# A change to a kernel

A Trainium2 kernel in raw Bass. Each change is traced through the code before it is run; then its result is given, and at the end why.

## The inputs

The reference program's inputs, by name, type and shape:

~~~text
L0_attn_x: float32 [4, 2048, 512]
L0_attn_ln_g: float32 [512]
L0_attn_ln_b: float32 [512]
L0_attn_W_qkv: float32 [512, 1536]
L0_attn_b_qkv: float32 [1536]
L0_attn_W_gate: float32 [512, 512]
L0_attn_b_gate: float32 [512]
L0_attn_W_proj: float32 [512, 512]
L0_attn_b_proj: float32 [512]
L0_ffn_U1: float32 [512, 128]
L0_ffn_V1: float32 [128, 2048]
L0_ffn_b1: float32 [2048]
L0_ffn_U2: float32 [2048, 128]
L0_ffn_V2: float32 [128, 512]
L0_ffn_b2: float32 [512]
~~~

## The kernel

This version passes the check below. Parts that the changes do not touch are left out, as marked.

~~~python
import concourse.bass as bass
from concourse import mybir
from contextlib import ExitStack
F32 = mybir.dt.float32
F32R = mybir.dt.float32r
ALU = mybir.AluOpType
ACT = mybir.ActivationFunctionType
AX = mybir.AxisListType
P = 128
BATCHES = 4
SEQ = 2048
DM = 512
HEAD = 32
DFF = 2048
RANK = 128
KT = DM // P
HPG = P // HEAD
FT = DFF // P
PAIRS = FT // 2
CHUNKS = BATCHES * SEQ // P
POSITIONS = SEQ // P
GROUP = 2 * P
GROUPS = CHUNKS // 2
EPS = 1e-5
NH = DM // HEAD
class Chunk:
    def __init__(self, p, off):
        self.p, self.off = p, off
        self.slot = off % 4
        self.half = off % 2
        m = 4 * p + off if isinstance(p, int) else None
        self.exists = m is None or 0 <= m < CHUNKS
        self.first = m is not None and m < BATCHES
        self.row = (p + off // 4) * P
    def done(self, per=1, i=1):
        return self.p * (4 * per) + (per * self.off + i)
    def dmas(self):
        return self.p * 16 + 16 * (self.off // 4 + 1)
class Group:
    def __init__(self, p, off):
        self.p, self.off = p, off
        g = 2 * p + off if isinstance(p, int) else None
        self.exists = g is None or 0 <= g < GROUPS
    def done(self, per=1, i=1):
        return self.p * (2 * per) + (per * self.off + i)
    def chunk(self, a):
        return Chunk(self.p, 2 * self.off + a)
def wait(eng, sem, value):
    if isinstance(value, int) and value <= 0:
        return
    eng.wait_ge(sem, value)
def is_last(p):
    return isinstance(p, int) and p == POSITIONS
def steps(step):
    for p in range(POSITIONS + 1):
        for b in range(BATCHES):
            step(p, b)
def block_kernel(nc, x, ln_g, ln_b, w_qkv, b_qkv, w_gate, b_gate, w_proj, b_proj,
                 u1, v1, b1, u2, v2, b2, out, carry_dram):
    ctx = ExitStack()
    with ctx:
        def sb(name, shape, dt=F32):
            return ctx.enter_context(nc.sbuf_tensor(name, shape, dt))
        def sb_over(name, over, shape, dt):
            with nc.sbuf_tensor(name, shape, F32) as first:
                pass
            return first, sb(over, shape, dt)
        def sem(name):
            return ctx.enter_context(nc.semaphore(name))
# ... lines 70 to 75 left out
        GATE, KEY, QUERY, VALUE = range(4)
# ... lines 77 to 80 left out
        b1_cols, g_cols, lnb_cols = cols[:, 0:FT], cols[:, FT:FT + KT], cols[:, FT + KT:FT + 2 * KT]
        causal_r = sb("causal", [P, P], F32R)
        causal = causal_r[:, :].bitcast(F32)
        ident = sb("ident", [P, P])
        minus_half, eps_col = sb("minus_half", [P, 1]), sb("eps_col", [P, 1])
        xs = sb("xs", [P, 4, DM])
        x1s = sb("x1s", [P, 4, DM])
        zs = sb("zs", [P, DM])
        gate = sb("gate", [P, DM])
        keys = sb("keys", [P, 2, DM])
        values = sb("values", [P, 2, DM])
        queries = sb("queries", [P, DM])
        key_hi, key_lo = sb("key_hi", [P, DM], F32R), sb("key_lo", [P, DM], F32R)
        key_sums = sb("key_sums", [P, DM])
        vector_rows = gate[0:FT + 2 * KT, 0:P]
        stats, moments = sb("stats", [P, 4, 6]), sb("moments", [P, 4, 2])
        small = sb("small", [P, 4, 6])
        stats1, moments1 = sb("stats1", [P, 6]), sb("moments1", [P, 2])
        small1 = sb("small1", [P, 2])
        gate_sum, gate_scale = sb("gate_sum", [P, 1]), sb("gate_scale", [P, 2])
        den = sb("den", [P, 3, NH])
        zt_hi, zt_lo = sb("zt_hi", [P, KT, P], F32R), sb("zt_lo", [P, KT, P], F32R)
        query_t, key_t = sb("query_t", [P, KT, P]), sb("key_t", [P, KT, P])
# ... lines 104 to 112 left out
        def bank(name):
            return ctx.enter_context(nc.psum_tensor(name, [P, DM], F32))
        ps_a = bank("ps_a")
        ps_b = bank("ps_b")
        ps_t = bank("ps_t")
        ps_c = bank("ps_c")
        ps_d = bank("ps_d")
        ps_h = [bank("ps_h0"), bank("ps_h1")]
        ps_q = bank("ps_q")
        ps_scores = [ps_c, ps_d, ps_t, ps_a]
        names = """vectors_turned cols_ready stage_hi stage_lo stage_bias consts_pool state_zero
            biases late_biases vectors wide bias_ready
            x_stats x_small z_ready xb_ready tz_done zt_hi_ready zt_ready
            gate_done gate_evac gate_sig gate_scale_ready
            key_done key_steps key_ready key_hi_ready key_lo_ready
            query_done query_steps value_done value_ready
            sums_done den_steps tk_done key_t_ready tq_done query_t_ready
            scores_done probs_ready state_done state_ready ot_done ot_hi_ready ot_ready
            y_done x1_steps x1_small z1_ready x1b_ready tx_done x1t_hi_ready x1t_ready
            p_done pt_hi_ready pt_ready h_done h_full_ready h_hi_ready h_lo_ready
            qacc_done qt_hi_ready qt_ready result_done result_ready carry_in""".split()
        s = {n: sem(n) for n in names}
        x_in = [sem(f"x_in{i}") for i in range(4)]
        stored = [sem(f"stored{i}") for i in range(4)]
        carry_out = [sem(f"carry_out{i}") for i in range(4)]
        stage_in = [sem(f"stage_in{i}") for i in range(6)]
        wq_v = w_qkv.rearrange("(k p) n -> k p n", p=P)
        wg_v = w_gate.rearrange("(k p) n -> k p n", p=P)
        tiles = [(wg_v[k, :, :], wx_hi[:, k, GATE, :], wx_lo[:, k, GATE, :], None, None) for k in range(KT)]
        for group, third in ((KEY, 1), (QUERY, 0), (VALUE, 2)):
# ... lines 143 to 146 left out
        flat = "p k n -> p (k n)"
# ... lines 148 to 158 left out
        FIRST = 4 * KT
        early_tiles = range(FIRST, FIRST + 3)
        late_tiles = [range(FIRST + 3, FIRST + 9), range(FIRST + 9, FIRST + 12), range(FIRST + 12, len(tiles))]
        def stage(t):
            i = t % 6
            return x1s[:, i, :] if i < 4 else h_full[:, i - 4, :]
# ... lines 165 to 169 left out
        def _(sp):
            def load_x(c):
                if not c.exists:
                    return
                wait(sp, s["x1_steps"], Chunk(c.p, c.off - 4).done(3, 1))
                sp.dma_start(xs[:, c.slot, :], x[c.slot, bass.ds(c.row, P), :]).then_inc(x_in[c.slot], 16)
            def store(c):
                sp.wait_ge(s["result_ready"], c.done())
                sp.dma_start(out[c.slot, bass.ds(c.row, P), :], x1s[:, c.slot, :]).then_inc(stored[c.slot], 16)
            at = 0
            for v, k in ((b1, FT), (ln_g, KT), (ln_b, KT)):
                sp.dma_start(vector_rows[at:at + k, :], v.rearrange("(k p) -> k p", p=P))\
                    .then_inc(s["vectors"], 16)
                at += k
            def load_tiles(ts):
                for t in ts:
                    src, slot = tiles[t][0], stage(t)
                    if t >= 6:
                        sp.wait_ge(s["stage_lo"], t - 5)
                        used = sum(w <= t - 6 for w in with_bias)
                        if used:
                            sp.wait_ge(s["stage_bias"], used)
                    dst = slot if len(src.shape) == 2 else slot.rearrange("p (k n) -> p k n", k=src.shape[1])
                    sp.dma_start(dst, src).then_inc(stage_in[t % 6], 16)
            load_x(Chunk(0, 0))
            load_tiles(range(8))
            load_x(Chunk(0, 1))
            load_tiles(range(8, FIRST))
            load_x(Chunk(0, 2))
            load_tiles(range(FIRST, FIRST + 6))
            def step(p, b):
                if isinstance(p, int) and 4 * p + b < 2:
                    load_tiles((range(FIRST + 6, FIRST + 9), range(FIRST + 9, len(tiles)))[b])
                if b % 2:
                    g = Group(p, (b - 5) // 2)
                    for a in range(2):
                        if g.exists:
                            store(g.chunk(a))
                c = Chunk(p, b)
                if c.exists:
                    sp.wait_ge(s["den_steps"], c.done(6, 2))
                    sp.dma_start(carry_dram[c.slot:c.slot + 1, :], key_sums[P - 1:P, :])\
                        .then_inc(carry_out[c.slot], 16)
                after = Chunk(p, b + 1)
                if after.exists and not after.first:
                    sp.wait_ge(carry_out[c.slot], c.dmas())
                    sp.dma_start(key_sums[:, :], carry_dram[after.slot:after.slot + 1, :].broadcast_to([P, DM]))\
                        .then_inc(s["carry_in"], 16)
                load_x(Chunk(p, b + 3))
# ... lines 219 to 223 left out
        def _(pool):
            E = nc.gpsimd
            E.memset(causal, 1.0).then_inc(s["consts_pool"], 1)
            E.memset(ident[:, :], 0.0).then_inc(s["consts_pool"], 1)
            E.memset(minus_half[:, :], -0.5).then_inc(s["consts_pool"], 1)
            E.memset(eps_col[:, :], EPS).then_inc(s["consts_pool"], 1)
            E.memset(probs[:, 0, :], 1.0).then_inc(s["consts_pool"], 1)
            pool.wait_ge(s["consts_pool"], 5)
            E.affine_select(out=causal_r[:, :], in_=causal, compare_op=ALU.is_ge, fill=0.0, base=0,
                            pattern=[[1, P]], channel_multiplier=-1).then_inc(s["consts_pool"], 1)
            E.affine_select(out=ident[:, :], in_=ident[:, :], compare_op=ALU.not_equal, fill=1.0, base=0,
                            pattern=[[-1, P]], channel_multiplier=1).then_inc(s["consts_pool"], 1)
            pool.wait_ge(s["cols_ready"], 1)
            for k in range(KT):
                E.tensor_scalar(lnb_wide[:, k, :], lnb_wide[:, k, :], lnb_cols[:, k:k + 1], 0.0,
                                ALU.mult, ALU.add).then_inc(s["wide"], 1)
            def tiny(out_, a, b, op, sem_):
                E.tensor_tensor(out_, a, b, op).then_inc(sem_, 1)
            def small_stats(c):
                if not c.exists:
                    return
                var, r, done = moments[:, c.slot, 1:2], small[:, c.slot, :], s["x_small"]
                pool.wait_ge(s["x_stats"], c.done(2, 2))
                wait(pool, s["value_ready"], Chunk(c.p, c.off - 4).done())
                tiny(r[:, 0:1], var, eps_col[:, :], ALU.add, done)
                pool.wait_ge(done, c.done(6, 1))
                tiny(r[:, 1:2], r[:, 0:1], minus_half[:, :], ALU.pow, done)
                pool.wait_ge(done, c.done(6, 2))
                tiny(r[:, 2:3], r[:, 1:2], r[:, 1:2], ALU.mult, done)
                pool.wait_ge(done, c.done(6, 3))
                tiny(r[:, 3:4], r[:, 2:3], var, ALU.mult, done)
                pool.wait_ge(done, c.done(6, 4))
                tiny(r[:, 5:6], r[:, 3:4], eps_col[:, :], ALU.add, done)
                pool.wait_ge(done, c.done(6, 5))
                tiny(r[:, 4:5], r[:, 5:6], minus_half[:, :], ALU.pow, done)
            def add_bias(c):
                if c.exists:
                    pool.wait_ge(s["z_ready"], c.done())
                    E.tensor_tensor(xs[:, c.slot, :], xs[:, c.slot, :], bias_proj[:, :], ALU.add)\
                        .then_inc(s["xb_ready"], 1)
            pool.wait_ge(s["consts_pool"], 7)
            small_stats(Chunk(0, 0))
            small_stats(Chunk(0, 1))
            pool.wait_ge(s["late_biases"], 16 * 2)
            add_bias(Chunk(0, 0))
            def h_tail(g, i):
                pool.wait_ge(s["h_hi_ready"], g.done(PAIRS, i + 1))
                E.tensor_tensor(h_lo[:, i % 2, :], h_full[:, i % 2, :], h_hi[:, i % 2, :].bitcast(F32),
                                ALU.subtract).then_inc(s["h_lo_ready"], 1)
            def step(p, b):
                n, c, d = Chunk(p, b), Chunk(p, b - 1), Chunk(p, b - 2)
                ffn = Group(p, (b - 3) // 2) if b % 2 else Group(p, (b - 4) // 2)
                pairs = range(4) if b % 2 else range(4, 8)
                if d.exists:
                    pool.wait_ge(s["z1_ready"], d.done())
                    E.tensor_tensor(x1s[:, d.slot, :], x1s[:, d.slot, :], bias_out[:, :], ALU.add)\
                        .then_inc(s["x1b_ready"], 1)
                if ffn.exists and b % 2 == 0 and not is_last(p):
                    h_tail(ffn, pairs[0])
                if n.exists:
                    eps_wide = eps_col[:, :].broadcast_to([P, DM])
                    pool.wait_ge(s["key_steps"], n.done(3, 3))
                    E.tensor_tensor(keys[:, n.half, :], keys[:, n.half, :], eps_wide, ALU.add)\
                        .then_inc(s["key_ready"], 1)
                if ffn.exists and not is_last(p):
                    if b % 2:
                        h_tail(ffn, pairs[0])
                    h_tail(ffn, pairs[1])
                add_bias(Chunk(p, b + 1))
                if n.exists:
                    pool.wait_ge(s["key_hi_ready"], n.done())
                    E.tensor_tensor(key_lo[:, :], keys[:, n.half, :], key_hi[:, :].bitcast(F32),
                                    ALU.subtract).then_inc(s["key_lo_ready"], 1)
                if ffn.exists and not is_last(p):
                    h_tail(ffn, pairs[2])
                    h_tail(ffn, pairs[3])
                if c.exists:
                    pool.wait_ge(s["x1_steps"], c.done(3, 3))
                    wait(pool, s["z1_ready"], d.done())
                    tiny(small1[:, 0:1], moments1[:, 1:2], eps_col[:, :], ALU.add, s["x1_small"])
                    pool.wait_ge(s["x1_small"], c.done(2, 1))
                    tiny(small1[:, 1:2], small1[:, 0:1], minus_half[:, :], ALU.pow, s["x1_small"])
                small_stats(Chunk(p, b + 2))
            steps(step)
        @block.scalar
        def _(act):
            E = nc.scalar
            act.dma_start(bias[:, GATE, :], b_gate.rearrange("(a n) -> a n", a=1).broadcast_to([P, DM]))\
                .then_inc(s["biases"], 16)
            act.wait_ge(s["vectors_turned"], 1)
            E.activation(cols[:, :], ps_q[:, 0:FT + 2 * KT], ACT.Copy).then_inc(s["cols_ready"], 1)
            act.wait_ge(s["cols_ready"], 1)
            def z_head(c):
                if c.exists:
                    act.wait_ge(s["tz_done"], c.done())
                    E.activation(zt_hi[:, :, :].rearrange(flat), ps_t[:, :], ACT.Copy)\
                        .then_inc(s["zt_hi_ready"], 1)
            def tile_heads(ts):
                for t in ts:
                    _, hi, _, k, _ = tiles[t]
                    act.wait_ge(stage_in[t % 6], 16 * (t // 6 + 1))
                    scale = 1.0 if k is None else g_cols[:, k:k + 1]
                    E.activation(hi, stage(t), ACT.Copy, scale=scale).then_inc(s["stage_hi"], 1)
            tile_heads(range(KT))
            z_head(Chunk(0, 0))
            tile_heads(range(KT, 6))
            b_row = b_qkv.rearrange("(a n) -> a n", a=1)
            for group, third in ((KEY, 1), (QUERY, 0), (VALUE, 2)):
                act.dma_start(bias[:, group, :], b_row[:, third * DM:(third + 1) * DM].broadcast_to([P, DM]))\
                    .then_inc(s["biases"], 16)
            tile_heads(range(6, FIRST))
            act.dma_start(bias_proj[:, :], b_proj.rearrange("(a n) -> a n", a=1).broadcast_to([P, DM]))\
                .then_inc(s["late_biases"], 16)
            act.dma_start(bias_out[:, :], b2.rearrange("(a n) -> a n", a=1).broadcast_to([P, DM]))\
                .then_inc(s["late_biases"], 16)
            def gelu(g, i):
                act.wait_ge(s["h_done"], g.done(PAIRS, i + 1))
                for a in range(2):
                    last = E.activation(h_full[:, i % 2, a * GROUP:(a + 1) * GROUP],
                                        ps_h[i % 2][:, a * GROUP:(a + 1) * GROUP], ACT.Gelu_apprx_tanh,
                                        bias=b1_cols[:, 2 * i + a:2 * i + a + 1])
                last.then_inc(s["h_full_ready"], 1)
            def step(p, b):
                n, c, d = Chunk(p, b), Chunk(p, b - 1), Chunk(p, b - 2)
                ffn = Group(p, (b - 3) // 2) if b % 2 else Group(p, (b - 4) // 2)
                pairs = range(4) if b % 2 else range(4, 8)
                if c.exists:
                    act.wait_ge(s["tq_done"], c.done())
                    E.activation(query_t[:, :, :].rearrange(flat), ps_t[:, :], ACT.Copy)\
                        .then_inc(s["query_t_ready"], 1)
                if n.exists:
                    act.wait_ge(s["gate_evac"], n.done())
                    E.activation(gate[:, :], gate[:, :], ACT.Sigmoid, accum_out=gate_sum[:, :])\
                        .then_inc(s["gate_sig"], 1)
                if isinstance(p, int) and 4 * p + b == 0:
                    tile_heads(early_tiles)
                if d.exists:
                    act.wait_ge(s["tx_done"], d.done())
                    E.activation(x1t_hi[:, :, d.half * P:(d.half + 1) * P],
                                 ps_t[:, :].rearrange("p (k n) -> p k n", k=KT), ACT.Copy)\
                        .then_inc(s["x1t_hi_ready"], 1)
                if c.exists:
                    act.wait_ge(s["tk_done"], c.done())
                    E.activation(key_t[:, :, :].rearrange(flat), ps_t[:, :], ACT.Copy)\
                        .then_inc(s["key_t_ready"], 1)
                if b % 2 and ffn.exists:
                    act.wait_ge(s["p_done"], ffn.done())
                    E.activation(pt_hi[:, :], ps_c[:, 0:GROUP], ACT.Copy).then_inc(s["pt_hi_ready"], 1)
                if ffn.exists and b % 2 == 0:
                    gelu(ffn, pairs[0])
                if ffn.exists and b % 2:
                    gelu(ffn, pairs[0])
                if ffn.exists:
                    gelu(ffn, pairs[1])
                if n.exists:
                    act.wait_ge(s["key_ready"], n.done())
                    E.activation(key_hi[:, :], keys[:, n.half, :], ACT.Copy).then_inc(s["key_hi_ready"], 1)
                if ffn.exists:
                    gelu(ffn, pairs[2])
                if c.exists:
                    act.wait_ge(s["ot_done"], c.done())
                    E.activation(ot_hi[:, :, :].rearrange(flat), ps_b[:, :], ACT.Copy)\
                        .then_inc(s["ot_hi_ready"], 1)
                z_head(Chunk(p, b + 1))
                if ffn.exists:
                    gelu(ffn, pairs[3])
                    if b % 2 == 0:
                        act.wait_ge(s["qacc_done"], ffn.done())
                        E.activation(qt_hi[:, :], ps_q[:, 0:GROUP], ACT.Copy).then_inc(s["qt_hi_ready"], 1)
                if isinstance(p, int) and 4 * p + b < 3:
                    tile_heads(late_tiles[b])
            steps(step)
        @block.vector
        def _(dve):
            E = nc.vector
            def x_stats_wait(c):
                if c.exists:
                    dve.wait_ge(x_in[c.slot], c.dmas())
                    wait(dve, s["x_small"], Chunk(c.p, c.off - 4).done(6, 6))
            def x_stats(c):
                if c.exists:
                    E.bn_stats(stats[:, c.slot, :], xs[:, c.slot, :]).then_inc(s["x_stats"], 1)
            def x_moments(c):
                if c.exists:
                    E.bn_aggr(moments[:, c.slot, :], stats[:, c.slot, :]).then_inc(s["x_stats"], 1)
            def x_norm(c):
                if c.exists:
                    dve.wait_ge(s["x_small"], c.done(6, 2))
                    before = Chunk(c.p, c.off - 3)
                    if before.exists:
                        dve.wait_ge(s["tx_done"], before.done())
                    E.tensor_scalar(zs[:, :], xs[:, c.slot, :], moments[:, c.slot, 0:1], small[:, c.slot, 1:2],
                                    ALU.subtract, ALU.mult).then_inc(s["z_ready"], 1)
            E.memset(state_bd[:, :, :, :].rearrange("p b k n -> p (b k n)"), 0.0).then_inc(s["state_zero"], 1)
            def first_stats(m):
                x_stats_wait(Chunk(0, m))
                x_stats(Chunk(0, m))
                dve.wait_ge(s["x_stats"], 2 * m + 1)
                x_moments(Chunk(0, m))
            first_stats(0)
            x_norm(Chunk(0, 0))
            dve.wait_ge(s["cols_ready"], 1)
            def z_tail(c):
                if c.exists:
                    dve.wait_ge(s["zt_hi_ready"], c.done())
                    E.tensor_tensor(zt_lo[:, :, :].rearrange(flat), ps_t[:, :],
                                    zt_hi[:, :, :].rearrange(flat).bitcast(F32), ALU.subtract)\
                        .then_inc(s["zt_ready"], 1)
            def tile_tails(ts):
                for t in ts:
                    _, hi, lo, k, _ = tiles[t]
                    dve.wait_ge(s["stage_hi"], t + 1)
                    if k is None:
                        E.tensor_tensor(lo, stage(t), hi.bitcast(F32), ALU.subtract)\
                            .then_inc(s["stage_lo"], 1)
                    else:
                        E.scalar_tensor_tensor(out=lo, in0=stage(t), scalar=g_cols[:, k:k + 1],
                                               in1=hi.bitcast(F32), op0=ALU.mult, op1=ALU.subtract)\
                            .then_inc(s["stage_lo"], 1)
            tile_tails(range(KT))
            z_tail(Chunk(0, 0))
            tile_tails(range(KT, 10))
            first_stats(1)
            tile_tails(range(10, FIRST))
            dve.wait_ge(s["biases"], 16 * 4)
            for i, group in enumerate(bias_order):
                dve.wait_ge(s["stage_bias"], KT * (i + 1))
                ps = bias_banks[i]
# ... lines 452 to 454 left out
            def squared_relu(n, done, chain, ps, group, dst, between=lambda: None):
                dve.wait_ge(done, n.done())
                E.scalar_tensor_tensor(out=dst, in0=ps[:, :], scalar=small[:, n.slot, 4:5],
                                       in1=bias[:, group, :], op0=ALU.mult, op1=ALU.add).then_inc(chain, 1)
                dve.wait_ge(chain, n.done(3, 1))
                E.scalar_tensor_tensor(out=dst, in0=dst, scalar=gate_scale[:, 1:2], in1=gate[:, :],
                                       op0=ALU.mult, op1=ALU.mult).then_inc(chain, 1)
                between()
                dve.wait_ge(chain, n.done(3, 2))
                E.scalar_tensor_tensor(out=dst, in0=dst, scalar=0.0, in1=dst, op0=ALU.max, op1=ALU.mult)\
                    .then_inc(chain, 1)
            def h_head(g, i, tail=False):
                dve.wait_ge(s["h_full_ready"], g.done(PAIRS, i + 1))
                E.tensor_copy(h_hi[:, i % 2, :], h_full[:, i % 2, :]).then_inc(s["h_hi_ready"], 1)
                if tail:
                    dve.wait_ge(s["h_hi_ready"], g.done(PAIRS, i + 1))
                    dve.wait_ge(s["h_lo_ready"], g.done(PAIRS, i))
                    E.tensor_tensor(h_lo[:, i % 2, :], h_full[:, i % 2, :], h_hi[:, i % 2, :].bitcast(F32),
                                    ALU.subtract).then_inc(s["h_lo_ready"], 1)
            def step(p, b):
# ... lines 475 to 478 left out
                def x1t_tail():
                    if d.exists:
                        dve.wait_ge(s["x1t_hi_ready"], d.done())
                        part = slice(d.half * P, (d.half + 1) * P)
                        E.tensor_tensor(x1t_lo[:, :, part], ps_t[:, :].rearrange("p (k n) -> p k n", k=KT),
                                        x1t_hi[:, :, part].bitcast(F32), ALU.subtract).then_inc(s["x1t_ready"], 1)
# ... lines 485 to 507 left out
                            E.tensor_tensor(x1s[:, r.slot, :], ps[:, :], x1s[:, r.slot, :], ALU.add)\
                                .then_inc(s["result_ready"], 1)
                if n.exists:
                    if c.exists:
                        dve.wait_ge(s["tq_done"], c.done())
                    squared_relu(n, s["query_done"], s["query_steps"], ps_b, QUERY, queries[:, :])
                x_norm(Chunk(p, b + 1))
                if b % 2 and ffn.exists:
                    dve.wait_ge(s["pt_hi_ready"], ffn.done())
                    E.tensor_tensor(pt_lo[:, :], ps_c[:, 0:GROUP], pt_hi[:, :].bitcast(F32), ALU.subtract)\
                        .then_inc(s["pt_ready"], 1)
                if ffn.exists and b % 2 == 0:
                    h_head(ffn, pairs[0], finishing)
                if n.exists:
                    dve.wait_ge(s["value_done"], n.done())
                    E.scalar_tensor_tensor(out=values[:, n.half, :], in0=ps_a[:, :],
                                           scalar=small[:, n.slot, 4:5], in1=bias[:, VALUE, :],
                                           op0=ALU.mult, op1=ALU.add).then_inc(s["value_ready"], 1)
                if isinstance(p, int) and 4 * p + b == 0:
                    tile_tails(early_tiles)
# ... lines 528 to 582 left out
                if c.exists:
# ... lines 584 to 586 left out
                    if before.exists:
                        dve.wait_ge(stored[c.slot], before.dmas())
                    E.tensor_tensor(x1s[:, c.slot, :], ps_a[:, :], xs[:, c.slot, :], ALU.add)\
                        .then_inc(s["x1_steps"], 1)
                    dve.wait_ge(s["x1_steps"], c.done(3, 1))
                    E.bn_stats(stats1[:, :], x1s[:, c.slot, :]).then_inc(s["x1_steps"], 1)
                    dve.wait_ge(s["x1_steps"], c.done(3, 2))
                    wait(dve, s["x1_small"], d.done(2, 2))
                ahead = Chunk(p, b + 2)
                x_stats_wait(ahead)
                x_stats(ahead)
                if c.exists:
                    E.bn_aggr(moments1[:, :], stats1[:, :]).then_inc(s["x1_steps"], 1)
                if ahead.exists:
                    dve.wait_ge(s["x_stats"], ahead.done(2, 1))
                if c.exists:
                    dve.wait_ge(s["x1_small"], c.done(2, 2))
                    after = Chunk(p, b + 1)
                    if after.exists:
                        dve.wait_ge(s["tz_done"], after.done())
                    elif d.exists:
                        dve.wait_ge(s["tx_done"], d.done())
                    E.tensor_scalar(zs[:, :], x1s[:, c.slot, :], moments1[:, 0:1], small1[:, 1:2],
                                    ALU.subtract, ALU.mult).then_inc(s["z1_ready"], 1)
                x_moments(ahead)
                if ffn.exists and b % 2 == 0:
                    dve.wait_ge(s["qt_hi_ready"], ffn.done())
# ... lines 614 to 619 left out
        def _(pe):
            E = nc.tensor
            def product(ps, weights, moving, start=True, stop=True):
                last = len(weights) - 1
                for i, ((wh, wl), (mh, ml)) in enumerate(zip(weights, moving)):
                    E.matmul(ps, wh, mh, start=start and i == 0, stop=False)
                    E.matmul(ps, wh, ml, start=False, stop=False)
                    mm = E.matmul(ps, wl, mh, start=False, stop=stop and i == last)
                return mm
            def transpose4(src, done):
                for k in range(KT):
                    mm = E.transpose(ps_t[:, k * P:(k + 1) * P], src[:, k * P:(k + 1) * P], ident[:, :])
                mm.then_inc(done, 1)
            def project(group, ps, done):
                product(ps[:, :], [(zt_hi[:, k, :], zt_lo[:, k, :]) for k in range(KT)],
                        [(wx_hi[:, k, group, :], wx_lo[:, k, group, :]) for k in range(KT)]).then_inc(done, 1)
            pe.wait_ge(s["vectors"], 48)
            pe.wait_ge(s["consts_pool"], 7)
            rows = FT + 2 * KT
            E.transpose(ps_q[:, 0:rows], vector_rows, ident[0:rows, 0:rows]).then_inc(s["vectors_turned"], 1)
            def bias_products(i):
                if i == 0:
                    pe.wait_ge(s["wide"], KT)
                for t in with_bias[KT * i:KT * (i + 1)]:
                    k = tiles[t][3]
                    pe.wait_ge(stage_in[t % 6], 16 * (t // 6 + 1))
                    E.matmul(bias_banks[i][:, :], lnb_wide[:, k, :], stage(t), start=k == 0, stop=k == KT - 1)\
                        .then_inc(s["stage_bias"], 1)
            def tz(c):
                if not c.exists:
                    return
                pe.wait_ge(s["z_ready"], c.done())
                before = Chunk(c.p, c.off - 2)
                if before.exists:
                    pe.wait_ge(s["probs_ready"], before.done(HPG, HPG))
                transpose4(zs, s["tz_done"])
            tz(Chunk(0, 0))
            bias_products(0)
            def h_pair(g, i):
                if i == 0:
                    pe.wait_ge(s["pt_ready"], g.done())
                if i >= 2:
                    pe.wait_ge(s["h_full_ready"], g.done(PAIRS, i - 1))
                else:
                    wait(pe, s["h_full_ready"], Group(g.p, g.off - 1).done(PAIRS, PAIRS - 1 + i))
                for a in range(2):
                    j = 2 * i + a
                    mm = product(ps_h[i % 2][:, a * GROUP:(a + 1) * GROUP], [(v1_hi[:, j, :], v1_lo[:, j, :])],
                                 [(pt_hi[:, :], pt_lo[:, :])])
                mm.then_inc(s["h_done"], 1)
            def q_pair(g, i):
                pe.wait_ge(s["h_lo_ready"], g.done(PAIRS, i + 1))
                if i == 0:
                    wait(pe, s["qt_ready"], Group(g.p, g.off - 1).done())
                cols = [slice(a * GROUP, (a + 1) * GROUP) for a in range(2)]
                mm = product(ps_q[:, 0:GROUP], [(u2_hi[:, 2 * i + a, :], u2_lo[:, 2 * i + a, :]) for a in range(2)],
                             [(h_hi[:, i % 2, q], h_lo[:, i % 2, q]) for q in cols],
                             start=i == 0, stop=i == PAIRS - 1)
                if i == PAIRS - 1:
                    mm.then_inc(s["qacc_done"], 1)
            def step(p, b):
# ... lines 681 to 684 left out
                if n.exists:
                    pe.wait_ge(s["zt_ready"], n.done())
                    if c.exists:
                        pe.wait_ge(s["den_steps"], c.done(6, 1))
# ... lines 689 to 691 left out
                    project(GATE, ps_b, s["gate_done"])
                    if not c.exists:
                        bias_products(2)
                        pe.wait_ge(s["stage_lo"], 2 * KT)
                if c.exists:
                    pe.wait_ge(s["den_steps"], c.done(6, 6))
                    if n.exists:
                        pe.wait_ge(s["zt_ready"], n.done())
                    else:
                        pe.wait_ge(s["probs_ready"], d.done(HPG, HPG))
                    transpose4(queries, s["tq_done"])
                if n.exists:
                    if d.exists:
                        pe.wait_ge(s["x1_steps"], d.done(3, 1))
                    project(KEY, ps_a, s["key_done"])
                    if not c.exists:
                        pe.wait_ge(s["stage_lo"], FIRST)
                if d.exists:
                    pe.wait_ge(s["z1_ready"], d.done())
                    if c.exists:
                        pe.wait_ge(s["query_t_ready"], c.done())
                    else:
                        pe.wait_ge(s["probs_ready"], d.done(HPG, HPG))
                    transpose4(zs, s["tx_done"])
                if result is not None and result.exists:
# ... lines 717 to 798 left out
                if c.exists:
                    pe.wait_ge(s["probs_ready"], c.done(HPG, HPG))
                    for ft in range(KT):
                        for j in range(HPG):
                            h = ft * HPG + j
                            mm = E.matmul(ps_b[HEAD * j:HEAD * (j + 1), ft * P:(ft + 1) * P],
                                          values[:, c.half, h * HEAD:(h + 1) * HEAD],
                                          probs[:, j, ft * P:(ft + 1) * P],
                                          start=c.first and ft == 0, stop=True,
                                          tile_position=(0, HEAD * j), skip_group_check=True)
                    mm.then_inc(s["ot_done"], 1)
                tz(Chunk(p, b + 1))
                if ffn.exists:
                    h_pair(ffn, pairs[3])
                    q_pair(ffn, pairs[2])
                if n.exists:
                    if c.exists:
                        pe.wait_ge(s["ot_ready"], c.done())
                    pe.wait_ge(s["key_lo_ready"], n.done())
                    E.matmul(ps_b[:, :], causal_r[:, :], key_hi[:, :], start=True, stop=False)
                    E.matmul(ps_b[:, :], causal_r[:, :], key_lo[:, :], start=False, stop=True)\
                        .then_inc(s["sums_done"], 1)
                if c.exists:
                    if c.first:
                        pe.wait_ge(s["stage_lo"], FIRST + KT)
                    pe.wait_ge(s["ot_ready"], c.done())
                    if n.exists:
# ... lines 826 to 833 left out
_INS = ['L0_attn_x', 'L0_attn_ln_g', 'L0_attn_ln_b', 'L0_attn_W_qkv', 'L0_attn_b_qkv', 'L0_attn_W_gate',
        'L0_attn_b_gate', 'L0_attn_W_proj', 'L0_attn_b_proj', 'L0_ffn_U1', 'L0_ffn_V1', 'L0_ffn_b1',
        'L0_ffn_U2', 'L0_ffn_V2', 'L0_ffn_b2']
def kernel(**inputs):
# ... lines 838 to 841 left out
    nc = _bacc.Bacc("TRN2", target_bir_lowering=False, num_devices=1, dynamic_dma_scratch_size=64)
    arrays, args = {}, []
    for name in _INS:
        a = _np.ascontiguousarray(inputs[name])
        arrays[name] = a
        args.append(nc.dram_tensor(name, a.shape, _mybir.dt.from_np(a.dtype), kind="ExternalInput").ap())
    out = nc.dram_tensor("out", (BATCHES, SEQ, DM), _mybir.dt.float32, kind="ExternalOutput").ap()
    carry_dram = nc.dram_tensor("carry_rows", (BATCHES, DM), _mybir.dt.float32, kind="Internal").ap()
    block_kernel(nc, *args, out, carry_dram)
    r = _run(nc, [arrays], core_ids=[0])
    return r.results[0]["out"]
~~~

## The check

Each version is built for the chip and then run in the instruction-level simulator with its race detector on. The run must end, and the outputs must be finite and agree with the reference within bounds. A version can fail by a data race, a semaphore race, a deadlock, NaN or inf, wrong values, a read of memory that it has not written, or a refusal by the build. The simulator fills memory that was never written with NaN and refuses most reads of bytes that still belong to an earlier tile.

## Change 1, to the kernel above

~~~diff
--- before.py
+++ after.py
@@ -56,7 +56,7 @@
         for b in range(BATCHES):
             step(p, b)
 def block_kernel(nc, x, ln_g, ln_b, w_qkv, b_qkv, w_gate, b_gate, w_proj, b_proj,
-                 u1, v1, b1, u2, v2, b2, out, carry_dram):
+                 u1, v1, b1, u2, v2, b2, x_turned, out, carry_dram, rows_dram):
     ctx = ExitStack()
     with ctx:
         def sb(name, shape, dt=F32):
@@ -84,6 +84,8 @@
         ident = sb("ident", [P, P])
         minus_half, eps_col = sb("minus_half", [P, 1]), sb("eps_col", [P, 1])
         xs = sb("xs", [P, 4, DM])
+        xt = sb("xt", [P, 2, KT, P])
+        rows = sb("rows", [P, 2, P, 2])
         x1s = sb("x1s", [P, 4, DM])
         zs = sb("zs", [P, DM])
         gate = sb("gate", [P, DM])
@@ -93,8 +95,7 @@
         key_hi, key_lo = sb("key_hi", [P, DM], F32R), sb("key_lo", [P, DM], F32R)
         key_sums = sb("key_sums", [P, DM])
         vector_rows = gate[0:FT + 2 * KT, 0:P]
-        stats, moments = sb("stats", [P, 4, 6]), sb("moments", [P, 4, 2])
-        small = sb("small", [P, 4, 6])
+        stats, small = sb("stats", [P, 4, 6]), sb("small", [P, 4, 8])
         stats1, moments1 = sb("stats1", [P, 6]), sb("moments1", [P, 2])
         small1 = sb("small1", [P, 2])
         gate_sum, gate_scale = sb("gate_sum", [P, 1]), sb("gate_scale", [P, 2])
@@ -122,7 +123,7 @@
         ps_scores = [ps_c, ps_d, ps_t, ps_a]
         names = """vectors_turned cols_ready stage_hi stage_lo stage_bias consts_pool state_zero
             biases late_biases vectors wide bias_ready
-            x_stats x_small z_ready xb_ready tz_done zt_hi_ready zt_ready
+            x_stats x_small z_ready xb_ready zt_hi_ready zt_ready
             gate_done gate_evac gate_sig gate_scale_ready
             key_done key_steps key_ready key_hi_ready key_lo_ready
             query_done query_steps value_done value_ready
@@ -133,6 +134,9 @@
             qacc_done qt_hi_ready qt_ready result_done result_ready carry_in""".split()
         s = {n: sem(n) for n in names}
         x_in = [sem(f"x_in{i}") for i in range(4)]
+        xt_in = [sem(f"xt_in{i}") for i in range(4)]
+        rows_out = [sem(f"rows_out{i}") for i in range(4)]
+        rows_in = [sem(f"rows_in{i}") for i in range(4)]
         stored = [sem(f"stored{i}") for i in range(4)]
         carry_out = [sem(f"carry_out{i}") for i in range(4)]
         stage_in = [sem(f"stage_in{i}") for i in range(6)]
@@ -173,6 +177,19 @@
                     return
                 wait(sp, s["x1_steps"], Chunk(c.p, c.off - 4).done(3, 1))
                 sp.dma_start(xs[:, c.slot, :], x[c.slot, bass.ds(c.row, P), :]).then_inc(x_in[c.slot], 16)
+                wait(sp, s["zt_ready"], Chunk(c.p, c.off - 2).done())
+                sp.dma_start(xt[:, c.half, :, :].rearrange(flat), x_turned[c.slot, c.row // P, :, :])\
+                    .then_inc(xt_in[c.slot], 16)
+            def turn_rows(c):
+                if not c.exists:
+                    return
+                sp.wait_ge(s["x_small"], c.done(6, 2))
+                sp.dma_start(rows_dram[c.slot, :, :], small[:, c.slot, 1:3]).then_inc(rows_out[c.slot], 16)
+                sp.wait_ge(rows_out[c.slot], c.dmas())
+                wait(sp, s["z_ready"], Chunk(c.p, c.off - 2).done(2, 2))
+                sp.dma_start(rows[:, c.half, :, :].rearrange("p t n -> p (t n)"),
+                             rows_dram[c.slot, :, :].rearrange("(a t) n -> a (t n)", a=1).broadcast_to([P, 2 * P]))\
+                    .then_inc(rows_in[c.slot], 16)
             def store(c):
                 sp.wait_ge(s["result_ready"], c.done())
                 sp.dma_start(out[c.slot, bass.ds(c.row, P), :], x1s[:, c.slot, :]).then_inc(stored[c.slot], 16)
@@ -192,12 +209,15 @@
                     dst = slot if len(src.shape) == 2 else slot.rearrange("p (k n) -> p k n", k=src.shape[1])
                     sp.dma_start(dst, src).then_inc(stage_in[t % 6], 16)
             load_x(Chunk(0, 0))
-            load_tiles(range(8))
+            load_tiles(range(6))
+            turn_rows(Chunk(0, 0))
+            load_tiles(range(6, 8))
             load_x(Chunk(0, 1))
             load_tiles(range(8, FIRST))
             load_x(Chunk(0, 2))
             load_tiles(range(FIRST, FIRST + 6))
             def step(p, b):
+                turn_rows(Chunk(p, b + 1))
                 if isinstance(p, int) and 4 * p + b < 2:
                     load_tiles((range(FIRST + 6, FIRST + 9), range(FIRST + 9, len(tiles)))[b])
                 if b % 2:
@@ -242,27 +262,39 @@
             def small_stats(c):
                 if not c.exists:
                     return
-                var, r, done = moments[:, c.slot, 1:2], small[:, c.slot, :], s["x_small"]
+                var, r, done = small[:, c.slot, 3:4], small[:, c.slot, :], s["x_small"]
                 pool.wait_ge(s["x_stats"], c.done(2, 2))
                 wait(pool, s["value_ready"], Chunk(c.p, c.off - 4).done())
                 tiny(r[:, 0:1], var, eps_col[:, :], ALU.add, done)
                 pool.wait_ge(done, c.done(6, 1))
                 tiny(r[:, 1:2], r[:, 0:1], minus_half[:, :], ALU.pow, done)
                 pool.wait_ge(done, c.done(6, 2))
-                tiny(r[:, 2:3], r[:, 1:2], r[:, 1:2], ALU.mult, done)
+                tiny(r[:, 5:6], r[:, 1:2], r[:, 1:2], ALU.mult, done)
                 pool.wait_ge(done, c.done(6, 3))
-                tiny(r[:, 3:4], r[:, 2:3], var, ALU.mult, done)
+                tiny(r[:, 6:7], r[:, 5:6], var, ALU.mult, done)
                 pool.wait_ge(done, c.done(6, 4))
-                tiny(r[:, 5:6], r[:, 3:4], eps_col[:, :], ALU.add, done)
+                tiny(r[:, 7:8], r[:, 6:7], eps_col[:, :], ALU.add, done)
                 pool.wait_ge(done, c.done(6, 5))
-                tiny(r[:, 4:5], r[:, 5:6], minus_half[:, :], ALU.pow, done)
+                tiny(r[:, 4:5], r[:, 7:8], minus_half[:, :], ALU.pow, done)
+            def normalize(c):
+                if not c.exists:
+                    return
+                mine = xt[:, c.half, :, :]
+                pool.wait_ge(xt_in[c.slot], c.dmas())
+                pool.wait_ge(rows_in[c.slot], c.dmas())
+                E.tensor_tensor(mine, mine, rows[:, c.half, :, 1].unsqueeze(1).broadcast_to([P, KT, P]),
+                                ALU.subtract).then_inc(s["z_ready"], 1)
+                pool.wait_ge(s["z_ready"], c.done(2, 1))
+                E.tensor_tensor(mine, mine, rows[:, c.half, :, 0].unsqueeze(1).broadcast_to([P, KT, P]),
+                                ALU.mult).then_inc(s["z_ready"], 1)
             def add_bias(c):
                 if c.exists:
-                    pool.wait_ge(s["z_ready"], c.done())
+                    pool.wait_ge(s["x_stats"], c.done(2, 1))
                     E.tensor_tensor(xs[:, c.slot, :], xs[:, c.slot, :], bias_proj[:, :], ALU.add)\
                         .then_inc(s["xb_ready"], 1)
             pool.wait_ge(s["consts_pool"], 7)
             small_stats(Chunk(0, 0))
+            normalize(Chunk(0, 0))
             small_stats(Chunk(0, 1))
             pool.wait_ge(s["late_biases"], 16 * 2)
             add_bias(Chunk(0, 0))
@@ -278,6 +310,8 @@
                     pool.wait_ge(s["z1_ready"], d.done())
                     E.tensor_tensor(x1s[:, d.slot, :], x1s[:, d.slot, :], bias_out[:, :], ALU.add)\
                         .then_inc(s["x1b_ready"], 1)
+                if b % 2 == 0:
+                    normalize(Chunk(p, b + 1))
                 if ffn.exists and b % 2 == 0 and not is_last(p):
                     h_tail(ffn, pairs[0])
                 if n.exists:
@@ -285,6 +319,8 @@
                     pool.wait_ge(s["key_steps"], n.done(3, 3))
                     E.tensor_tensor(keys[:, n.half, :], keys[:, n.half, :], eps_wide, ALU.add)\
                         .then_inc(s["key_ready"], 1)
+                if b % 2:
+                    normalize(Chunk(p, b + 1))
                 if ffn.exists and not is_last(p):
                     if b % 2:
                         h_tail(ffn, pairs[0])
@@ -315,8 +351,11 @@
             act.wait_ge(s["cols_ready"], 1)
             def z_head(c):
                 if c.exists:
-                    act.wait_ge(s["tz_done"], c.done())
-                    E.activation(zt_hi[:, :, :].rearrange(flat), ps_t[:, :], ACT.Copy)\
+                    act.wait_ge(s["z_ready"], c.done(2, 2))
+                    before = Chunk(c.p, c.off - 1)
+                    if before.exists:
+                        act.wait_ge(s["value_done"], before.done())
+                    E.activation(zt_hi[:, :, :].rearrange(flat), xt[:, c.half, :, :].rearrange(flat), ACT.Copy)\
                         .then_inc(s["zt_hi_ready"], 1)
             def tile_heads(ts):
                 for t in ts:
@@ -324,14 +363,14 @@
                     act.wait_ge(stage_in[t % 6], 16 * (t // 6 + 1))
                     scale = 1.0 if k is None else g_cols[:, k:k + 1]
                     E.activation(hi, stage(t), ACT.Copy, scale=scale).then_inc(s["stage_hi"], 1)
-            tile_heads(range(KT))
-            z_head(Chunk(0, 0))
-            tile_heads(range(KT, 6))
+            tile_heads(range(6))
             b_row = b_qkv.rearrange("(a n) -> a n", a=1)
             for group, third in ((KEY, 1), (QUERY, 0), (VALUE, 2)):
                 act.dma_start(bias[:, group, :], b_row[:, third * DM:(third + 1) * DM].broadcast_to([P, DM]))\
                     .then_inc(s["biases"], 16)
-            tile_heads(range(6, FIRST))
+            tile_heads(range(6, 8))
+            z_head(Chunk(0, 0))
+            tile_heads(range(8, FIRST))
             act.dma_start(bias_proj[:, :], b_proj.rearrange("(a n) -> a n", a=1).broadcast_to([P, DM]))\
                 .then_inc(s["late_biases"], 16)
             act.dma_start(bias_out[:, :], b2.rearrange("(a n) -> a n", a=1).broadcast_to([P, DM]))\
@@ -399,21 +438,16 @@
             def x_stats_wait(c):
                 if c.exists:
                     dve.wait_ge(x_in[c.slot], c.dmas())
-                    wait(dve, s["x_small"], Chunk(c.p, c.off - 4).done(6, 6))
+                    before = Chunk(c.p, c.off - 4)
+                    wait(dve, s["x_small"], before.done(6, 6))
+                    if before.exists:
+                        dve.wait_ge(rows_out[c.slot], before.dmas())
             def x_stats(c):
                 if c.exists:
                     E.bn_stats(stats[:, c.slot, :], xs[:, c.slot, :]).then_inc(s["x_stats"], 1)
             def x_moments(c):
                 if c.exists:
-                    E.bn_aggr(moments[:, c.slot, :], stats[:, c.slot, :]).then_inc(s["x_stats"], 1)
-            def x_norm(c):
-                if c.exists:
-                    dve.wait_ge(s["x_small"], c.done(6, 2))
-                    before = Chunk(c.p, c.off - 3)
-                    if before.exists:
-                        dve.wait_ge(s["tx_done"], before.done())
-                    E.tensor_scalar(zs[:, :], xs[:, c.slot, :], moments[:, c.slot, 0:1], small[:, c.slot, 1:2],
-                                    ALU.subtract, ALU.mult).then_inc(s["z_ready"], 1)
+                    E.bn_aggr(small[:, c.slot, 2:4], stats[:, c.slot, :]).then_inc(s["x_stats"], 1)
             E.memset(state_bd[:, :, :, :].rearrange("p b k n -> p (b k n)"), 0.0).then_inc(s["state_zero"], 1)
             def first_stats(m):
                 x_stats_wait(Chunk(0, m))
@@ -421,12 +455,11 @@
                 dve.wait_ge(s["x_stats"], 2 * m + 1)
                 x_moments(Chunk(0, m))
             first_stats(0)
-            x_norm(Chunk(0, 0))
             dve.wait_ge(s["cols_ready"], 1)
             def z_tail(c):
                 if c.exists:
                     dve.wait_ge(s["zt_hi_ready"], c.done())
-                    E.tensor_tensor(zt_lo[:, :, :].rearrange(flat), ps_t[:, :],
+                    E.tensor_tensor(zt_lo[:, :, :].rearrange(flat), xt[:, c.half, :, :].rearrange(flat),
                                     zt_hi[:, :, :].rearrange(flat).bitcast(F32), ALU.subtract)\
                         .then_inc(s["zt_ready"], 1)
             def tile_tails(ts):
@@ -440,9 +473,9 @@
                         E.scalar_tensor_tensor(out=lo, in0=stage(t), scalar=g_cols[:, k:k + 1],
                                                in1=hi.bitcast(F32), op0=ALU.mult, op1=ALU.subtract)\
                             .then_inc(s["stage_lo"], 1)
-            tile_tails(range(KT))
+            tile_tails(range(8))
             z_tail(Chunk(0, 0))
-            tile_tails(range(KT, 10))
+            tile_tails(range(8, 10))
             first_stats(1)
             tile_tails(range(10, FIRST))
             dve.wait_ge(s["biases"], 16 * 4)
@@ -511,7 +544,6 @@
                     if c.exists:
                         dve.wait_ge(s["tq_done"], c.done())
                     squared_relu(n, s["query_done"], s["query_steps"], ps_b, QUERY, queries[:, :])
-                x_norm(Chunk(p, b + 1))
                 if b % 2 and ffn.exists:
                     dve.wait_ge(s["pt_hi_ready"], ffn.done())
                     E.tensor_tensor(pt_lo[:, :], ps_c[:, 0:GROUP], pt_hi[:, :].bitcast(F32), ALU.subtract)\
@@ -601,10 +633,7 @@
                     dve.wait_ge(s["x_stats"], ahead.done(2, 1))
                 if c.exists:
                     dve.wait_ge(s["x1_small"], c.done(2, 2))
-                    after = Chunk(p, b + 1)
-                    if after.exists:
-                        dve.wait_ge(s["tz_done"], after.done())
-                    elif d.exists:
+                    if d.exists:
                         dve.wait_ge(s["tx_done"], d.done())
                     E.tensor_scalar(zs[:, :], x1s[:, c.slot, :], moments1[:, 0:1], small1[:, 1:2],
                                     ALU.subtract, ALU.mult).then_inc(s["z1_ready"], 1)
@@ -645,15 +674,6 @@
                     pe.wait_ge(stage_in[t % 6], 16 * (t // 6 + 1))
                     E.matmul(bias_banks[i][:, :], lnb_wide[:, k, :], stage(t), start=k == 0, stop=k == KT - 1)\
                         .then_inc(s["stage_bias"], 1)
-            def tz(c):
-                if not c.exists:
-                    return
-                pe.wait_ge(s["z_ready"], c.done())
-                before = Chunk(c.p, c.off - 2)
-                if before.exists:
-                    pe.wait_ge(s["probs_ready"], before.done(HPG, HPG))
-                transpose4(zs, s["tz_done"])
-            tz(Chunk(0, 0))
             bias_products(0)
             def h_pair(g, i):
                 if i == 0:
@@ -695,9 +715,7 @@
                         pe.wait_ge(s["stage_lo"], 2 * KT)
                 if c.exists:
                     pe.wait_ge(s["den_steps"], c.done(6, 6))
-                    if n.exists:
-                        pe.wait_ge(s["zt_ready"], n.done())
-                    else:
+                    if d.exists:
                         pe.wait_ge(s["probs_ready"], d.done(HPG, HPG))
                     transpose4(queries, s["tq_done"])
                 if n.exists:
@@ -807,7 +825,6 @@
                                           start=c.first and ft == 0, stop=True,
                                           tile_position=(0, HEAD * j), skip_group_check=True)
                     mm.then_inc(s["ot_done"], 1)
-                tz(Chunk(p, b + 1))
                 if ffn.exists:
                     h_pair(ffn, pairs[3])
                     q_pair(ffn, pairs[2])
@@ -845,8 +862,12 @@
         a = _np.ascontiguousarray(inputs[name])
         arrays[name] = a
         args.append(nc.dram_tensor(name, a.shape, _mybir.dt.from_np(a.dtype), kind="ExternalInput").ap())
+    x = arrays["L0_attn_x"].reshape(BATCHES, POSITIONS, P, KT, P)
+    arrays["x_turned"] = _np.ascontiguousarray(x.transpose(0, 1, 4, 3, 2)).reshape(BATCHES, POSITIONS, P, DM)
+    args.append(nc.dram_tensor("x_turned", (BATCHES, POSITIONS, P, DM), _mybir.dt.float32, kind="ExternalInput").ap())
     out = nc.dram_tensor("out", (BATCHES, SEQ, DM), _mybir.dt.float32, kind="ExternalOutput").ap()
     carry_dram = nc.dram_tensor("carry_rows", (BATCHES, DM), _mybir.dt.float32, kind="Internal").ap()
-    block_kernel(nc, *args, out, carry_dram)
+    rows_dram = nc.dram_tensor("turned_rows", (BATCHES, P, 2), _mybir.dt.float32, kind="Internal").ap()
+    block_kernel(nc, *args, out, carry_dram, rows_dram)
     r = _run(nc, [arrays], core_ids=[0])
     return r.results[0]["out"]
~~~

### Trace

1. The diff in order.
- Signature: `x_turned` and `rows_dram` are added.
- SBUF: `xt` is 2·4·128·4 = 4096 B per partition and `rows` is 2·128·2·4 = 2048 B. `moments` goes and `small` widens to 8 columns.
- Semaphores: `tz_done` goes; `xt_in`, `rows_out` and `rows_in` come, four each.
- SP: `load_x` also fills `xt`. `turn_rows` sends `small[1:3]` to DRAM and back to all partitions, at the prologue and at each step's top.
- Pool: scratch columns move to 5, 6, 7. `normalize` is new, and `add_bias` waits on `x_stats`.
- ACT and DVE: `z_head` and `z_tail` read `xt`; `x_norm` goes; `bn_aggr` writes `small[2:4]`; start-up order changes.
- PE: `tz` goes, and the query transpose waits on `probs_ready` of d.
- Host: `x_turned` is built.

2. Is the layout right? The host array is (batch, position, feature, k, token), flattened to 512 columns as k·128+token. So `xt[f,k,t]` is x[t,k·128+f], which is what the four transposes of `zs` put in `ps_t`. The argument is appended after `b2`, matching the signature.

3. Are the statistics read from the right columns? `bn_aggr` gives mean at 2 and variance at 3; Pool writes the `pow` result at 1. The DMA takes 1:3, so `rows[...,0]` is the inverse deviation and `rows[...,1]` the mean. `normalize` subtracts index 1 and multiplies by index 0. Scratch columns 5, 6, 7 and result 4 are disjoint from the DMA's bytes, and readers still use 4:5.

4. Can `small` be overwritten under the DMA? Chunk 4 reuses slot 0. `x_stats_wait` waits for `x_small` ≥ 6 and `rows_out[0]` ≥ 16 before `bn_aggr`. Pool rewrites column 1 only after `x_stats` ≥ 10, which follows that wait. Column 4 is held by `value_ready` ≥ 1.

5. DRAM round trip. The second DMA follows `sp.wait_ge(rows_out[c.slot], c.dmas())`, a full count of 16. The Trainium skill (DMA: Bandwidth & Descriptors) asks for exactly this wait, since a shared queue does not order two DMAs. For chunk 4, the rewrite of `rows_dram[0]` waits for `x_small` ≥ 26; Pool produced that after `normalize(0)` had waited for `rows_in[0]`, so the old read has landed.

6. Slots of `rows` and `xt`. `rows` for chunk 2 waits for `z_ready` ≥ 2, both operations of chunk 0; chunks 0 and 1 compute -2 and 0 and skip. `xt` for chunk 2 waits for `zt_ready` ≥ 1, after DVE's read, which itself waited for ACT's. For chunk 6 the value is 5. Pool's two operations have `z_ready` ≥ 2c+1 between them.

7. Can a semaphore be met by another increment? `xt_in[0]` moves from 16 to 32 only after `zt_ready` ≥ 3, past the wait of chunk 0. `rows_in[0]` and `rows_out[0]` move on after `x_small` ≥ 26, past DVE's and Pool's waits. All `z_ready` increments come from Pool in order.

8. Start-up deadlock? SP loads tiles 0 to 5, then waits for `x_small` ≥ 2. That needs `x_in[0]`, `cols_ready` and `wide`, none behind SP's position. Tiles 6 and 7 wait for `stage_lo` 1 and 2. ACT does heads 0 to 7 and then `z_head(0)`; DVE does tails 0 to 7 and then `z_tail(0)`. Pool's `normalize(0)` precedes `late_biases`. `load_x(0,2)` needs `zt_ready` ≥ 1, now reachable. Closed.

9. Middle trip, step 6. SP's top needs `x_small` for chunk 7 at its second step, from the end of Pool's step 5, and `z_ready` ≥ 12. Pool's `normalize(7)` needs that SP transfer. SP's step 5 ends on `zt_ready` ≥ 7 (chunk 6) and `den_steps` of chunk 5, whose `sums_done` comes from PE's step 5. Neither printed producer needs Pool beyond step 5. The odd step adds its normalization after `key_ready`; the store at step 5 needs chunks 0 and 1, and nothing printed ties their results to Pool's later work.

10. Could weight loads in SP's step 1 hold back `turn_rows(3)`? From the visible shapes, tiles after 16 are about 4+1+4+4+1 = 14, so 30 in all. The last, 29, waits for `stage_lo` ≥ 24, tile 23, in `late_tiles[0]` of step 0. No circle. The exact list is left out.

11. Bank `ps_t` without `tz`: the query transpose in step b follows scores of d from step b-1, and `probs_ready` of d waits for their reading. At step 1, d does not exist, no z product occupies the bank, and `den_steps` ≥ 6 has passed. At the last trip d exists and the wait holds.

12. `zt_hi` and `zt_lo`: ACT waits for `value_done` of the previous chunk, DVE waits for ACT. Whether VALUE is the last projection is left out (step), though DVE evacuates query before value. `zs` now has only the second normalization as writer, and its `tx_done` of d closes the WAR.

13. `add_bias` changes `xs` after `bn_stats` has read it: `x_stats` ≥ 2c+1. No normalization reads `xs` now.

14. Operands: `normalize` is an SBUF-only Pool `tensor_tensor` with a zero-step middle dimension; no PSUM is touched. Local `rows` in the PE function shadows the buffer only there. At (15,3), `Chunk(15,4)` is 64 and skips.

15. Space: growth is 6144 B. A rough sum of the buffers, with those left out implied by their names and uses, comes near 220 KiB against 224 KiB, after the overlay by `sb_over`. Lines 70 to 80 and 104 to 112 are left out, so the total cannot be formed. This is an open risk of a refusal. A hidden use of `moments` or `tz_done` would also refuse, and none is printed.

16. Weighing: no race, deadlock or wrong value follows from the printed lines. The riskiest new access is the reread of `rows_dram`, closed by the `rows_out` wait. The forecast is a pass, with space as the main doubt.

Verdict before the run: it passes the check (chance of passing: 70 in 100).

### Result

The version failed with a data race.

~~~text
PsumBankConflict: PSUM bank conflict (core 0): PE WRITE(ps_b) and the earlier DVE READ(ps_b) both use PSUM bank 1, partitions 0-31, and nothing orders them: the earlier instruction is DVE instruction #32 and engine PE is only synchronized with DVE instructions through #31.
Prior Instruction I-5562 : DVE TensorScalarPtr wait:S[query_done]>=1 out=[dt.float32@queries_set:[[512, 128], [1, 512]]] in=[dt.float32@ps_b_set:[[512, 128], [1, 512]], dt.float32@small_set+4:[[32, 128], [1, 1]], dt.float32@bias_set+1024:[[2048, 128], [1, 512]]] op0=AluOpType.mult reverse0=False op1=AluOpType.add reverse1=False apply_transpose=False is_tensor_scalar_addr=False is_scalar_tensor_tensor=True is_tensor_tensor_scan=False negate_second_output=False  update:S[query_steps]++1
Current Instruction I-11106 :  PE Matmult wait:S[key_lo_ready]>=1 out=[dt.float32@ps_b_set:[[512, 128], [1, 512]]] in=[dt.float32r@key_hi_set:[[512, 128], [1, 512]], dt.float32r@causal_set:[[128, 128], [1, 128]]] start_tensor_calc=True stop_tensor_calc=False tile_size=(128, 128) tile_position=(0, 0) 
~~~

## Trying a fix

The message says that PE's write to `ps_b`, waiting for `key_lo_ready` ≥ 1, is the running-sum matmul of chunk 0. The unordered reader is DVE's first instruction in `squared_relu` for QUERY, which waits for `query_done` ≥ 1. PE knows DVE only through #31, the reader being #32. At step 0 `c` does not exist, so the `ot_ready` wait is skipped; `key_lo_ready` reaches back only to DVE's key work. Before the change, `x_norm` followed the query evacuation, and `tz(Chunk(p, b + 1))` waited for its `z_ready` ahead of the sums. The change removed `tz`. The repair must make the sums wait for that read: `query_steps` ≥ `n.done(3, 1)`, directly before the write. Restoring `tz` would undo the purpose. The later GATE write already waits for `den_steps`.

~~~diff
--- before.py
+++ after.py
@@ -832,4 +832,5 @@
                     if c.exists:
                         pe.wait_ge(s["ot_ready"], c.done())
+                    pe.wait_ge(s["query_steps"], n.done(3, 1))
                     pe.wait_ge(s["key_lo_ready"], n.done())
                     E.matmul(ps_b[:, :], causal_r[:, :], key_hi[:, :], start=True, stop=False)
~~~

The first of three `query_steps` increments belongs to the reading instruction, and the other increments follow it on DVE, so the count 3n+1 is sound. No circle is expected: the read needs only earlier PE work, and the removed `tz` wait demanded it sooner. Later chunks gain a harmless wait. The build got as far as the run, so space is settled. What remains is a second ordering that `tz_done` or `z_ready` supplied to a left-out line. Chance of passing: 80 in 100.

The patched version passed the check.

The pass confirms that the unordered query read was the fault, and the wait cures it: `query_steps` ≥ `n.done(3, 1)` is the completion of that read. Only step 0 is shown to need it. From step 1 on, PE's products of `values` and `probs` write `ps_b` between the query projection and the sums, ahead of the new wait, and they passed the check. The query read is therefore already ordered there by an earlier wait, such as the one for `probs_ready`, whose producer is left out, and the new wait adds no order in those steps. No part of the change is given up. The patched version was not run on a chip.

## Why change 1 failed

The rule comes from the message and the Trainium skill's PSUM page: two engines on one bank and quadrant need an order, and the hardware does not arbitrate. Before the change that order was a side effect of DVE's `z_ready`, through the wait in `tz` and also through Pool's wait in `add_bias`, which stood ahead of `key_lo_ready`; afterwards `z_ready` is Pool's and `add_bias` waits on `x_stats`. A chip could overwrite the query product or raise `PSUM_COLLISION`.

The trace in hindsight. Step 11 went wrong by scope: it followed the removed `tz` only through `ps_t`. Step 1 listed the loss of `tz` and `x_norm`, and no step asked what PE's `pe.wait_ge(s["z_ready"], c.done())` had also ordered. Step 16's "no race" was therefore false: it took in no other bank that this wait had protected.

The printed code pointed to the fault, though DVE's key work is in left-out lines; that it does not cover the query read is known from the message's #31 and #32. The wait `if c.exists: pe.wait_ge(s["ot_ready"], c.done())` before the sums matmuls is empty in step 0. Tracing `key_lo_ready` back through `key_hi_ready` and `key_ready` reaches `key_steps`, never `query_steps`, while the diff's context shows `squared_relu(n, s["query_done"], s["query_steps"], ps_b, QUERY, queries[:, :])` directly before the deleted `x_norm`.

The space doubt in step 15 did not materialise: the failing version built, and the patched version adds only a wait.

To carry over. When a change deletes a wait or moves its increment to another engine, list every later access, on the waiting engine and on engines that wait for it in turn, that relied on the order it carried, in every bank and buffer, and recheck first trips where a conditional wait is skipped.
